# A change to a kernel

A Trainium2 kernel in raw Bass. Each change is traced through the code before it is run; then its result is given, and at the end why.

## The inputs

The reference program's inputs, by name, type and shape:

~~~text
L0_attn_x: float32 [2, 2048, 256]
L0_attn_Wq: float32 [256, 256]
L0_attn_Wk: float32 [256, 256]
L0_attn_Wv: float32 [256, 512]
L0_attn_Wg: float32 [256, 512]
L0_attn_Wgk1: float32 [256, 16]
L0_attn_Wgk2: float32 [16, 256]
L0_attn_bgk2: float32 [256]
L0_attn_Wo: float32 [512, 256]
L0_attn_g_norm_weight: float32 [128]
L0_ffn_Wr: float32 [256, 8]
L0_ffn_W1: float32 [8, 256, 384]
L0_ffn_W2: float32 [8, 384, 256]
L0_ffn_W3: float32 [8, 256, 384]
L1_attn_ln_gamma: float32 [256]
L1_attn_ln_beta: float32 [256]
L1_attn_W_in: float32 [256, 1024]
L1_attn_conv_w: float32 [512, 1, 4]
L1_attn_conv_b: float32 [512]
L1_attn_A_log: float32 [16]
L1_attn_B_mat: float32 [16, 512]
L1_attn_C_mat: float32 [512, 16]
L1_attn_D_vec: float32 [512]
L1_attn_Wd: float32 [512, 512]
L1_attn_bd: float32 [512]
L1_attn_W_out: float32 [512, 256]
L1_ffn_Wq: float32 [2048, 256]
L1_ffn_keys: float32 [8, 128, 2, 128]
L1_ffn_W_in: float32 [512, 256]
L1_ffn_W_out: float32 [256, 512]
L1_ffn_in_a: float32 [4096, 256]
L1_ffn_in_b: float32 [4096, 512]
L1_ffn_out_a: float32 [4096, 512]
L1_ffn_out_b: float32 [4096, 256]
L2_attn_W_ret: float32 [256, 256]
L2_attn_b_ret: float32 [256]
L2_attn_ln1_scale: float32 [256]
L2_attn_ln1_bias: float32 [256]
L2_attn_W1: float32 [256, 1024]
L2_attn_b1: float32 [1024]
L2_attn_W2: float32 [1024, 256]
L2_attn_b2: float32 [256]
L2_attn_ln2_scale: float32 [256]
L2_attn_ln2_bias: float32 [256]
L2_ffn_k0: bool [512, 1024]
L2_ffn_k1: bool [1024, 1024]
L2_ffn_k2: bool [1024, 256]
L2_ffn_s0: float32 []
L2_ffn_s1: float32 []
L2_ffn_s2: float32 []
L3_attn_q_proj_weight: float32 [256, 256]
L3_attn_k_proj_weight: float32 [256, 256]
L3_attn_v_proj_weight: float32 [256, 256]
L3_attn_o_proj_weight: float32 [256, 256]
L3_ffn_theta: float32 [256, 256]
L3_ffn_phi: float32 [256, 256]
L3_ffn_theta_noise: float32 [256, 256]
L3_ffn_phi_noise: float32 [256, 256]
~~~

## The kernel

This version passes the check below. Parts that the changes do not touch are left out, as marked.

~~~python
from contextlib import ExitStack
import concourse.bass as bass
from concourse import mybir
ALU = mybir.AluOpType
ACT = mybir.ActivationFunctionType
F32 = mybir.dt.float32
F32R = mybir.dt.float32r
BF16 = mybir.dt.bfloat16
U32 = mybir.dt.uint32
I32 = mybir.dt.int32
U8 = mybir.dt.uint8
AX = mybir.AxisListType
T = 4096
NB = 8
BW = 512
# ... lines 16 to 19 left out
class Step:
    def __init__(self, sem, by=1):
        self.sem, self.by, self.n, self.at, self.known = sem, by, 0, {}, False
    def tick(self, *key):
        self.n += self.by
        self.at[key] = self.n
        return self.sem, self.by
    def has(self, *key):
        if not self.known or any(isinstance(k, int) and k < 0 for k in key):
            return self.sem, self.at.get(key, 0) if self.known else 0
        return self.sem, self.at[key]
    def now(self):
        return self.sem, self.n
    def total(self):
        return self.sem, max(self.at.values(), default=0)
class Stage:
    def __init__(self, sem, name):
        self.pe, self.dve, self.act, self.pool = (Step(sem(f"{name}_{e}")) for e in ("pe", "dve", "act", "pool"))
    def steps(self):
        return [self.pe, self.dve, self.act, self.pool]
class Banks:
    def __init__(self, tiles):
        self.tiles, self.slot, self.before, self.empty = tiles, {}, {}, {}
        self.restart()
    def restart(self):
        self.i, self.last, self.kept = 0, [None] * len(self.tiles), [None] * len(self.tiles)
    def fill(self, *key, keep=False):
        n = len(self.tiles)
        i = next((self.i + j) % n for j in range(n) if self.kept[(self.i + j) % n] is None)
        self.i = i + 1
        self.slot[key], self.before[key], self.last[i] = i, self.last[i], key
        if keep:
            self.kept[i] = key
        return self.tiles[i]
    def unkeep(self, *key):
        self.kept[self.slot[key]] = None
    def freed(self, *key):
        return [s.has(*k) for s, k in self.empty.get(self.before[key], [])]
    def tile(self, *key):
        return self.tiles[self.slot.get(key, 0)]
    def emptied(self, step, *key):
        if (step, key) not in self.empty.setdefault(key, []):
            self.empty[key].append((step, key))
        return step.tick(*key)
class Mute:
    def then_inc(self, *_):
        return self
def silent(*_, **__):
    return Mute()
class Engine:
    def __init__(self, eng, ops):
        self.eng, self.seen = eng, {}
        (self.matmul, self.transpose, self.tensor_tensor, self.tensor_scalar, self.scalar_tensor_tensor,
         self.tensor_copy, self.reciprocal, self.memset, self.max, self.max_index, self.tensor_tensor_scan,
         self.tensor_tensor_reduce, self.tensor_reduce, self.activation, self.affine_select, self.iota,
         self.indirect_dma_start, self.dma_start, self.preload_act_table_set) = ops
    def wait_ge(self, sem, value):
        if self.eng is not None and value > self.seen.get(id(sem), 0):
            self.seen[id(sem)] = value
            self.eng.wait_ge(sem, value)
    def wait_all(self, waits):
        for sem, value in waits:
            self.wait_ge(sem, value)
# ... lines 83 to 100 left out
def weave(*gens):
    live = [[g, w, 0.0] for g, w in gens]
    while live:
        live.sort(key=lambda e: e[2])
        e = live[0]
        try:
            next(e[0])
            e[2] += e[1]
        except StopIteration:
            live.remove(e)
def chain(pe, out, pairs, start=True, stop=True):
    for i, (w, x) in enumerate(pairs):
        m = pe.matmul(out, w, x, start=start and i == 0, stop=stop and i == len(pairs) - 1, skip_group_check=True)
    return m
def build(nc, d, out):
    ctx = ExitStack()
    with ctx:
# ... lines 118 to 135 left out
        PS = [PAIR[i // 2][:, i % 2, :] for i in range(8)]
        xT = sb("xT", [128, 2, T])
        xn = sb("xn", [128, 2, T])
# ... lines 139 to 143 left out
        rstd = [sb(f"rstd{i}", [128, 8]) for i in range(4)]
# ... lines 145 to 150 left out
        def both(t, n):
            return t[:, :, n * BW:(n + 1) * BW]
# ... lines 153 to 176 left out
        def pe_norm(pe, S, ps, key, src, ready, sq, rs):
            p = ps.fill(*key, "mu")
            pe.wait_ge(*K.dve.has("ones"))
            pe.wait_all(ready)
            pe.wait_all(ps.freed(*key, "mu"))
            chain(pe, p[:, :], [(onesm[:, :], src[:, k, :]) for k in range(2)]).then_inc(*S.pe.tick(*key, "mu"))
            yield
            p = ps.fill(*key, "var")
            pe.wait_ge(*S.act.has(*key, "sq"))
            pe.wait_all(ps.freed(*key, "var"))
            for c in range(4):
                m = chain(pe, p[:, c:c + 1], [(sq[:, k, c * 128:(c + 1) * 128], onesm[:, 0:1]) for k in range(2)])
            m.then_inc(*S.pe.tick(*key, "var"))
            yield
            p = ps.fill(*key, "bc")
            pe.wait_ge(*K.pool.has("ident"))
            pe.wait_ge(*S.dve.has(*key, "rstd"))
            pe.wait_all(ps.freed(*key, "bc"))
            for c in range(4):
                m = chain(pe, p[:, c * 128:(c + 1) * 128], [(rs[:, 4 + c:5 + c].broadcast_to([128, 128]), ident[:, :])])
            m.then_inc(*S.pe.tick(*key, "bc"))
        def dve_norm(dve, S, ps, key, src, xa, xa_free, rs, scale_bias=None, dst=None, dst_free=()):
            p = ps.tile(*key, "mu")
            dve.wait_all(xa_free)
            dve.wait_ge(*S.pe.has(*key, "mu"))
            dve.tensor_tensor(xa, src, p[:, None, :].broadcast_to([128, 2, BW]), ALU.subtract).then_inc(
                *ps.emptied(S.dve, *key, "mu"))
            yield
            dve.wait_ge(*S.act.has(*key, "var"))
            dve.reciprocal(rs[:, 4:8], rs[:, 0:4]).then_inc(*S.dve.tick(*key, "rstd"))
            yield
            p = ps.tile(*key, "bc")
            dve.wait_ge(*S.dve.has(*key, "mu"))
            dve.wait_ge(*S.pe.has(*key, "bc"))
            dve.tensor_tensor(xa, xa, p[:, None, :].broadcast_to([128, 2, BW]), ALU.mult).then_inc(
                *ps.emptied(S.dve, *key, "bc"))
            if scale_bias is not None:
                s_, b_ = scale_bias
                dve.wait_ge(*S.dve.has(*key, "bc"))
                dve.wait_all(dst_free)
                for k in range(2):
                    v = dve.tensor_scalar(dst[:, k, :], xa[:, k, :], s_[:, k:k + 1], b_[:, k:k + 1], ALU.mult, ALU.add)
                v.then_inc(*S.dve.tick(*key, "out"))
        def act_norm(act, S, ps, key, xa, sq, sq_free, rs, rs_free):
            act.wait_all(sq_free)
            act.wait_ge(*S.dve.has(*key, "mu"))
            act.activation(sq, xa, ACT.Square).then_inc(*S.act.tick(*key, "sq"))
            yield
            p = ps.tile(*key, "var")
            act.wait_all(rs_free)
            act.wait_ge(*S.pe.has(*key, "var"))
            act.activation(rs[:, 0:4], p[:, 0:4], ACT.Sqrt, bias=epsc[:, 0:1]).then_inc(*ps.emptied(S.act, *key, "var"))
            yield
# ... lines 230 to 260 left out
        def layer0():
            TILES = 2 * T // 128 + 7
            NC = T // 128
            NXS, NGY = 6, 8
# ... lines 265 to 277 left out
            S_ = sb("S", [128, 2, 128])
# ... lines 279 to 285 left out
            at = sb("at", [128, 4, 128])
# ... lines 287 to 310 left out
            xs = [sb(f"xs{i}", [128, 256]) for i in range(NXS)]
# ... lines 312 to 336 left out
            def x_ln(n):
                return LN.dve.has(n, "bc")
# ... lines 339 to 366 left out
            def pe_attn(pe):
                pe.wait_ge(*W0.total())
                for n in range(NB):
# ... lines 370 to 386 left out
                    for c in range(4):
# ... lines 388 to 403 left out
                        for h in (0, 2, 1, 3):
                            hs = slice(64 * (h % 2), 64 * (h % 2) + 64)
# ... lines 406 to 520 left out
            def dve_attn(dve):
                for n in range(NB):
# ... lines 523 to 557 left out
                    for c in range(4):
# ... lines 559 to 564 left out
                        for h in range(4):
                            hs = slice(64 * (h % 2), 64 * (h % 2) + 64)
# ... lines 567 to 581 left out
                        for j in range(2):
                            for h in range(2):
                                hs = slice(64 * h, 64 * h + 64)
# ... lines 585 to 612 left out
                dve.tensor_copy(lg[:, :, :].rearrange("p a b -> p (a b)"), psf.tile("gate")[:, 0:256]).then_inc(
                    *psf.emptied(FF.dve, "gate"))
# ... lines 615 to 730 left out
            def act_attn(act):
                for n in range(NB):
# ... lines 733 to 752 left out
                    for c in range(4):
# ... lines 754 to 756 left out
                        act.activation(vt[c % 2][:, :], psa.tile("v", n, c)[:, :], ACT.Copy).then_inc(
# ... lines 758 to 762 left out
                        act.activation(ob[:, :, c * 128:(c + 1) * 128], psa.tile("o", n, c)[:, :].rearrange("p (h t) -> p h t", h=4),
                                       ACT.Copy).then_inc(*psa.emptied(AT.act, "o", n, c))
                    yield
                    for h in range(4):
                        if h % 2 == 0:
# ... lines 768 to 771 left out
                            for i in (h, h + 1):
                                act.wait_ge(*(AT.dve.has("gated", n, i - 2) if i > 1 else AT.dve.has("k", n, 1)))
                                act.wait_ge(*AT.pe.has("g", n, i))
                                act.activation(gsil[i % 2][:, :], psa.tile("g", n, i)[:, :], ACT.Silu).then_inc(
# ... lines 776 to 781 left out
                            for i in (h, h + 1):
                                act.wait_ge(*AT.act.has("ms", n, i))
                                act.activation(rms[i % 2][:, :], rms[i % 2][:, :], ACT.Exp, scale=-0.5).then_inc(
# ... lines 785 to 787 left out
            def act_route(act):
# ... lines 789 to 795 left out
                act.activation(w8[:, 1, :], w8[:, 0, :], ACT.Exp).then_inc(*FF.act.tick("w1"))
            def act_moe(act):
                yield from delay(BEFORE)
                def columns(i):
                    act.wait_ge(*FF.pe.has("g", i - 2))
                    act.wait_ge(*FF.pe.has("xT", i))
                    act.activation(xsT[i % 2][:, :, :].rearrange("p a b -> p (a b)"), psf.tile("xT", i)[:, 0:256],
                                   ACT.Copy).then_inc(*psf.emptied(FF.act, "xT", i))
                columns(0)
                for i in range(TILES):
# ... lines 806 to 809 left out
                    act.activation(sil[i % 2][:, :, :].rearrange("p a b -> p (a b)"), psf.tile("h", i)[:, 0:384],
                                   ACT.Silu).then_inc(*psf.emptied(FF.act, "h", i))
# ... lines 812 to 821 left out
            def pool_moe(pool):
# ... lines 823 to 827 left out
                pool.wait_ge(*ZERO.total())
# ... lines 829 to 837 left out
                pool.wait_ge(*SCAT.total())
# ... lines 839 to 848 left out
                for y in YSO:
                    pool.wait_ge(*y.total())
                def back(c):
                    pool.wait_ge(*FF.pe.has("moe", c - NGY))
                    pool.wait_ge(*FF.dve.has("both", c - NGY))
# ... lines 854 to 860 left out
                yield from delay(AFTER - AFTER // 2)
# ... lines 862 to 866 left out
            def pool(pool):
# ... lines 868 to 883 left out
                for _ in pool_moe(pool):
# ... lines 885 to 887 left out
        def layer1():
# ... lines 889 to 891 left out
            Wi = sb("mWi", [128, 2, 1024])
            Wd = sb("mWd", [128, 4, 512])
            Wu = sb("mWo", [128, 4, 256])
            Bm = sb("mB", [128, 4, 16])
            Cm = sb("mC", [16, 512])
            Al = sb("mA", [16, 1])
            vec = sb("vec1", [128, 32])
            cw = sb("mcw", [128, 4, 4])
# ... lines 900 to 902 left out
            xsb = sb("xsb", [128, 4, 3 + BW])
            u = sb("u", [128, 4, BW])
            bg = [sb(f"bg{i}", [128, 2, BW]) for i in range(2)]
            sA = sb("sA", [16, 1])
            o16 = sb("o16", [128, 16])
            tm = [sb(f"tm{i}", [128, BW]) for i in range(4)]
            dl = sb("dl", [16, BW])
            Bx = hs = sb("Bx", [16, BW])
            hl = sb("hl", [16, 1])
# ... lines 912 to 927 left out
            gam, bet, cvb, bd, Dv = vec[:, 0:2], vec[:, 2:4], vec[:, 4:8], vec[:, 8:12], vec[:, 12:16]
            NT = 32
            W1K, W1M, W1P = load("w1k"), load("w1m"), load("w1p")
            GAT = [[load(f"g{half}{h}") for h in range(8)] for half in range(2)]
            LN, SW, MA, PR = stage("ln1"), stage("keys"), stage("mamba"), stage("peer")
            psm, psk = banks(PS[0:3]), banks(PS[3:8])
            pe_all, dve_all, act_all = norm_all(LN, psm, [bg[0][:, :, :], bg[1][:, :, :], u[:, 0:2, :], u[:, 2:4, :]],
                                                lambda n: [])
            names = ("ln1", "keys", "mamba", "peer")
            def x_ln(n):
                return LN.dve.has(n, "bc")
            def sp(sp):
                sp.dma_start(WqK, d["pWq"]).then_inc(*W1K.tick("pWq"))
                sp.dma_start(keys, d["keys"]).then_inc(*W1K.tick("keys"))
                for t_, n_ in ((Wi, "mWi"), (Wd, "mWd"), (Wu, "mWo"), (Bm, "mB"), (cw, "mcw")):
                    sp.dma_start(t_[:, :, :], d[n_]).then_inc(*W1M.tick(n_))
                for t_, n_ in ((Cm, "mC"), (Al, "mA"), (vec, "vec1")):
                    sp.dma_start(t_[:, :], d[n_]).then_inc(*W1M.tick(n_))
# ... lines 946 to 948 left out
            def pe_keys(pe):
                for _ in range(10):
                    yield
                pe.wait_ge(*W1K.total())
# ... lines 953 to 961 left out
            def act_keys(act):
                for _ in range(10):
                    yield
                for kk in range(2):
                    for g in range(4):
                        act.wait_ge(*SW.pe.has("ws", kk, g))
                        act.activation(WS[:, kk, g * 512:(g + 1) * 512], psk.tile("ws", kk, g)[:, :], ACT.Copy).then_inc(
                            *psk.emptied(SW.act, "ws", kk, g))
                        yield
# ... lines 971 to 1029 stand in the diff
                for g in range(4):
                    p = psk.fill("rt", t, g)
                    pe.wait_ge(*SW.act.has("ws", 1, g))
                    pe.wait_all(psk.freed("rt", t, g))
                    chain(pe, p[:, :], [(xn[:, k, ts], WS[:, k, g * 512:(g + 1) * 512]) for k in range(2)]).then_inc(
                        *PR.pe.tick("rt", t, g))
                    yield
            def pe_peer(pe):
                for t in range(2):
                    yield from pe_route(pe, t)
                def first_half(t):
# ... lines 1041 to 1043 left out
                    for k in range(2):
                        m = pe.transpose(p[:, k * 128:(k + 1) * 128], xn[:, k, ts], ident[:, :])
                    m.then_inc(*PR.pe.tick("xt", t))
                    p = psk.fill("hid", t)
                    pe.wait_ge(*W1P.total())
                    pe.wait_all(psk.freed("hid", t))
                    chain(pe, p[:, :], [(xn[:, k, ts], Pi[:, k, :]) for k in range(2)]).then_inc(*PR.pe.tick("hid", t))
                def finish(t):
# ... lines 1052 to 1054 left out
                    for m in range(2):
                        ms = slice(m * 128, (m + 1) * 128)
                        chain(pe, p[:, ms], [(Po[:, k, ms], hgT[:, k * 128:(k + 1) * 128]) for k in range(4)], stop=False)
# ... lines 1058 to 1062 left out
                for t in range(NT):
                    for _ in range(3):
# ... lines 1065 to 1067 left out
                    for _ in range(4):
                        yield
                    for i, _ in enumerate(pe_route(pe, t + 2) if t + 2 < NT else iter(range(4))):
# ... lines 1071 to 1079 left out
                    for _ in range(4):
                        yield
                    if t + 1 < NT:
                        first_half(t + 1)
                    yield
# ... lines 1085 to 1160 stand in the diff
                        dve.tensor_tensor(blk(xT, m, n), blk(xT, m, n), psm.tile("mamba", n, m)[:, :], ALU.add).then_inc(
                            *x_add(psm, n, "mamba", n, m))
# ... lines 1163 to 1169 stand in the diff
                    dve.wait_ge(*PR.dve.has("gt", t - 1))
                    dve.wait_ge(*PR.pe.has("rt", t, g))
                    dve.wait_ge(*PR.dve.has("mx0"))
                    dve.tensor_reduce(mx[:, 4 * g:4 * g + 4, 0], p[:, :].rearrange("p (i k) -> p i k", i=4), AX.X, ALU.max).then_inc(
# ... lines 1174 to 1191 left out
            def dve_peer(dve):
                dve.memset(mx[:, :, :], NEG).then_inc(*PR.dve.tick("mx0"))
                for t in range(2):
                    yield from dve_route(dve, t)
                for t in range(NT):
                    ts = slice(t * 128, (t + 1) * 128)
                    gt_ = gte[t % 3]
                    for h in range(8):
# ... lines 1200 to 1202 left out
                        dve.tensor_tensor_reduce(out=GA[:, h, 0:256], in0=xt_[:, :], in1=GA[:, h, 0:256], scale=1.0,
# ... lines 1204 to 1223 left out
                    for i, _ in enumerate(dve_route(dve, t + 2) if t + 2 < NT else iter(range(4))):
# ... lines 1225 to 1229 left out
                    for h in range(8):
# ... lines 1231 to 1233 left out
                        dve.tensor_tensor_reduce(out=GB[:, h, 0:512], in0=hg[:, :], in1=GB[:, h, 0:512], scale=1.0,
# ... lines 1235 to 1244 left out
                dve.wait_ge(*PR.pe.has("oacc", t, 1, 7))
                dve.wait_ge(*x_before(t // 4))
                dve.tensor_tensor(xT[:, :, ts], xT[:, :, ts], psk.tile("peer", t)[:, 0:256].rearrange("p (m t) -> p m t", m=2),
                                  ALU.add).then_inc(*x_add(psk, t // 4, "peer", t))
# ... lines 1249 to 1282 stand in the diff
                        act.wait_ge(*MA.act.has("abs", n, i))
# ... lines 1284 to 1306 stand in the diff
                def first_half(t):
                    act.wait_ge(*PR.dve.has("lin", t - 1, 7))
                    act.wait_ge(*PR.pe.has("xt", t))
                    act.activation(xt_[:, :], psk.tile("xt", t)[:, 0:256], ACT.Copy).then_inc(*psk.emptied(PR.act, "xt", t))
                def diagonals(t):
                    act.wait_ge(*PR.dve.has("lout", t))
                    act.wait_ge(*PR.pe.has("hgT", t))
                    for h in range(8):
                        act.wait_ge(*PR.pe.has("oacc", t - 1, 1, h))
                        act.activation(dg[h], ident[:, :], ACT.Copy, scale=lin[:, 8 + h:9 + h]).then_inc(*PR.act.tick("dg", t, h))
                first_half(0)
                for t in range(NT):
                    yield
                    if t:
                        diagonals(t - 1)
                    yield
                    for _ in range(4):
                        yield
                    act.wait_ge(*PR.pe.has("oacc", t - 1, 1, 7))
                    act.wait_ge(*PR.dve.has("hacc", t, 7))
                    act.activation(hg[:, :], hacc[:, :], ACT.Gelu).then_inc(*PR.act.tick("hg", t))
                    yield
                    for i in range(5):
                        yield
                    act.wait_ge(*PR.pe.has("hgT", t))
                    act.activation(hgT[:, :], psk.tile("hgT", t)[:, :], ACT.Copy).then_inc(*psk.emptied(PR.act, "hgT", t))
                    for _ in range(4):
                        yield
                    if t + 1 < NT:
                        first_half(t + 1)
                    yield
                diagonals(NT - 1)
            def act(act):
                act_all(act, act_keys(act))
                act.wait_ge(*W1M.total())
# ... lines 1342 to 1348 stand in the diff
                                        in_offset=bass.IndirectOffsetOnAxis(ap=idx[t % 3][:, h:h + 1], axis=0),
                                        bounds_check=4095, oob_is_err=False).then_inc(*GAT[half][h].tick(t))
            def pool(pool):
                pool.wait_ge(*LN.pe.total())
                pool.wait_ge(*SW.pe.total())
# ... lines 1354 to 1364 left out
        def layer2():
# ... lines 1366 to 1388 left out
            LN, SG, RT, BN = stage("ln2"), stage("signs"), stage("reten"), stage("binary")
# ... lines 1390 to 1393 left out
            def x_ln(n):
                return LN.dve.has(n, "bc")
# ... lines 1396 to 1405 left out
            def dve_signs(dve):
                f_ = fa[:, 4, :]
                for _ in range(2):
                    yield
                dve.wait_ge(*WK0.total())
                for k in range(2):
                    for hf in range(2):
                        cs = slice(hf * 512, (hf + 1) * 512)
                        dve.wait_ge(*SG.dve.now())
# ... lines 1415 to 1419 left out
                for _ in range(3):
                    yield
                dve.wait_ge(*WK1.total())
# ... lines 1423 to 1426 left out
                for _ in range(3):
                    yield
                dve.wait_ge(*WK2.total())
                dve.tensor_scalar(K2[:, :, :], raw[:, 0:2, :].rearrange("p a (b c) -> p (a b) c", b=4), 2.0, -1.0, ALU.mult,
                                  ALU.add).then_inc(*SG.dve.tick("K2"))
            def no_signs():
                for _ in range(2 + 4 + 3 + 4 + 3):
                    yield
            def pe_reten(pe):
                pe.wait_ge(*W2R.total())
                for n in range(NB):
                    for m in range(2):
                        p = psr.fill("sig", n, m)
                        pe.wait_ge(*x_ln(n))
                        pe.wait_all(psr.freed("sig", n, m))
                        chain(pe, p[:, :], [(Wr[:, k, m * 128:(m + 1) * 128], blk(xn, k, n)) for k in range(2)]).then_inc(
                            *RT.pe.tick("sig", n, m))
                    yield
                    yield from pe_norm(pe, RT, psr, ("n1", n), e_, [RT.dve.has("e", n, 1)], bh[1], rstd[0])
                    yield
                    before = None
                    for m in range(9):
                        if m < 8:
# ... lines 1450 to 1452 left out
                            chain(pe, p[:, :], [(W1[:, k, m * 128:(m + 1) * 128], h_[:, k, :]) for k in range(2)]).then_inc(
# ... lines 1454 to 1466 left out
                    yield from pe_norm(pe, RT, psr, ("n2", n), e_, [RT.dve.has("y", n, 1)], bh[1], rstd[1])
# ... lines 1468 to 1470 left out
            def pe_binary(pe):
                for n in range(NB):
                    for m in range(8):
# ... lines 1474 to 1478 left out
                        chain(pe, p[:, :], [q for k in range(2) for q in pairs(K0[:, k, ms], xa[:, 0, k, :], xa[:, 1, k, :])]).then_inc(
# ... lines 1480 to 1509 left out
            def dve_reten(dve):
                for n in range(NB):
                    for m in range(2):
# ... lines 1513 to 1519 left out
                        dve.wait_ge(*RT.dve.has("scan", n, m))
                        dve.tensor_copy(rl[:, m:m + 1], sig[:, BW - 1:BW]).then_inc(*RT.dve.tick("rl", n, m))
                        dve.wait_ge(*RT.dve.has("rl", n, m))
                        dve.wait_ge(*x_ln(n))
# ... lines 1524 to 1543 left out
                    dve.tensor_tensor(both(xT, n), both(xT, n), h_, ALU.add).then_inc(*x_add(None, n, "reten", n))
                    yield
            def dve_binary(dve):
                def split_x(n):
                    dve.wait_ge(*x_ln(n))
                    dve.wait_ge(*BN.pe.has("f1", n - 1, 7))
                    dve.tensor_copy(xa[:, 0, :, :], both(xn, n)).then_inc(*BN.dve.tick("xa", n))
# ... lines 1551 to 1580 left out
            def act_reten(act):
                act.wait_ge(*SG.dve.has("K2"))
                for n in range(NB):
# ... lines 1584 to 1592 left out
                    for m in range(8):
                        act.wait_ge(*RT.pe.has("y", *((n, m - 2) if m > 1 else (n - 1, m + 6))))
                        act.wait_ge(*RT.pe.has("f", n, m))
                        act.activation(fa[:, 3 + m % 2, :], psr.tile("f", n, m)[:, :], ACT.Gelu_apprx_tanh,
                                       bias=b1[:, m:m + 1]).then_inc(*psr.emptied(RT.act, "f", n, m))
# ... lines 1598 to 1642 left out
        def layer3():
# ... lines 1644 to 1712 left out
            class Tail:
                def __init__(self):
                    self.gen = iter(())
# ... lines 1716 to 2207 left out
        def _(eng):
            pe_program(tensor_engine(nc, eng))
        @block.vector
        def _(eng):
            dve_program(vector_engine(nc, eng))
        @block.scalar
        def _(eng):
            act_program(scalar_engine(nc, eng))
        @block.gpsimd
        def _(eng):
            pool_program(pool_engine(nc, eng))
        @block.sync
        def _(eng):
# ... lines 2221 to 2287 left out
~~~

## The check

Each version is built for the chip and then run in the instruction-level simulator with its race detector on. The run must end, and the outputs must be finite and agree with the reference within bounds. A version can fail by a data race, a semaphore race, a deadlock, NaN or inf, wrong values, a read of memory that it has not written, or a refusal by the build. The simulator fills memory that was never written with NaN and refuses most reads of bytes that still belong to an earlier tile. The race detector takes semaphore waits and drains, with what follows from them, as order. Queue order serves between TensorE's matmuls and transposes, except in the row-tile case below; on another engine it does not order a compute instruction's write after an earlier compute instruction's read, whatever the distance. It also counts as data races, when nothing orders them, two engines on one PSUM bank and 32-partition quadrant, reads included; two matmuls from different row tiles of one tiling mode into one bank and quadrant; and two Pool instructions in which different Q7 cores both read or both write the same 16 partitions, the cores being counted from each operand's start partition. A wait on an engine's compute instruction covers its earlier compute instructions. Most reads of SBUF or PSUM bytes last written under another tensor's name are refused, padding included.

## Change 1, to the kernel above

~~~diff
--- before.py
+++ after.py
@@ -971,59 +971,79 @@
             def no_keys():
                 for _ in range(18):
                     yield
+            SLOTS = 29
+            class Slots:
+                def __init__(self):
+                    self.now = 0
+                def to(self, slot):
+                    while self.now < slot:
+                        self.now += 1
+                        yield
             def pe_mamba(pe):
                 pe.wait_ge(*W1M.total())
-                for n in range(NB):
-                    hn = bg[0]
-                    yield from pe_norm(pe, MA, psm, ("n", n), both(xn, n), [x_ln(n)], bg[1], rstd[0])
-                    yield
-                    for i in range(4):
-                        p = psm.fill("xs", n, i)
-                        pe.wait_ge(*MA.dve.has("n", n, "out"))
-                        pe.wait_all(psm.freed("xs", n, i))
-                        chain(pe, p[:, :], [(Wi[:, k, i * 128:(i + 1) * 128], hn[:, k, :]) for k in range(2)]).then_inc(
-                            *MA.pe.tick("xs", n, i))
-                        yield
-                    p = psm.fill("B", n)
-                    pe.wait_ge(*MA.act.has("u", n, 3))
-                    pe.wait_all(psm.freed("B", n))
-                    chain(pe, p[0:16, :], [(Bm[:, k, :], u[:, k, :]) for k in range(4)]).then_inc(*MA.pe.tick("B", n))
-                    for i in range(4):
-                        p = psm.fill("d", n, i)
-                        pe.wait_all(psm.freed("d", n, i))
-                        chain(pe, p[:, :], [(Wd[:, k, i * 128:(i + 1) * 128], u[:, k, :]) for k in range(4)]).then_inc(
-                            *MA.pe.tick("d", n, i))
-                        yield
-                        if i == 0:
-                            pd = psm.fill("delta", n, keep=True)
-                            pe.wait_ge(*MA.dve.has("o16"))
-                            pe.wait_all(psm.freed("delta", n))
-                        pe.wait_ge(*MA.dve.has("d", n, i))
-                        chain(pe, pd[0:16, :], [(o16[:, :], tm[relu_slot[i]][:, :])], start=i == 0, stop=False).then_inc(
-                            *MA.pe.tick("relu", n, i))
-                    yield
-                    pe.wait_ge(*MA.act.has("lnp", n))
-                    chain(pe, pd[0:16, :], [(o16[:, :], tm[0][:, :])], start=False).then_inc(*MA.pe.tick("delta", n))
-                    psm.unkeep("delta", n)
-                    yield
-                    for i in range(4):
-                        p = psm.fill("c", n, i)
-                        pe.wait_ge(*MA.dve.has("scan", n))
-                        pe.wait_all(psm.freed("c", n, i))
-                        pe.matmul(p[:, :], Cm[:, i * 128:(i + 1) * 128], hs[:, :], start=True, stop=True).then_inc(
-                            *MA.pe.tick("c", n, i))
-                        p = psm.fill("gate", n, i)
-                        pe.wait_all(psm.freed("gate", n, i))
-                        chain(pe, p[:, :], [(Wi[:, k, 512 + i * 128:512 + (i + 1) * 128], hn[:, k, :])
-                                            for k in range(2)]).then_inc(*MA.pe.tick("gate", n, i))
-                        yield
+                def out_of(n):
                     for m in range(2):
                         p = psm.fill("mamba", n, m)
                         pe.wait_ge(*MA.dve.has("y", n, 3))
                         pe.wait_all(psm.freed("mamba", n, m))
                         chain(pe, p[:, :], [(Wu[:, k, m * 128:(m + 1) * 128], u[:, k, :]) for k in range(4)]).then_inc(
                             *MA.pe.tick("out", n, m))
-                    yield
+                for n in range(NB):
+                    hn, at = bg[0], Slots()
+                    for slot, _ in enumerate(pe_norm(pe, MA, psm, ("n", n), both(xn, n), [x_ln(n)], bg[1], rstd[0])):
+                        yield from at.to((2, 4)[slot])
+                        if n and slot == 0:
+                            out_of(n - 1)
+                    for i in range(4):
+                        yield from at.to(6 + i)
+                        p = psm.fill("xs", n, i)
+                        pe.wait_ge(*MA.dve.has("n", n, "out"))
+                        pe.wait_all(psm.freed("xs", n, i))
+                        chain(pe, p[:, :], [(Wi[:, k, i * 128:(i + 1) * 128], hn[:, k, :]) for k in range(2)]).then_inc(
+                            *MA.pe.tick("xs", n, i))
+                    yield from at.to(13)
+                    p = psm.fill("B", n)
+                    pe.wait_ge(*MA.act.has("u", n, 3))
+                    pe.wait_all(psm.freed("B", n))
+                    chain(pe, p[0:16, :], [(Bm[:, k, :], u[:, k, :]) for k in range(4)]).then_inc(*MA.pe.tick("B", n))
+                    for i in range(6):
+                        yield from at.to(13 + i)
+                        if i < 4:
+                            p = psm.fill("d", n, i)
+                            pe.wait_all(psm.freed("d", n, i))
+                            chain(pe, p[:, :], [(Wd[:, k, i * 128:(i + 1) * 128], u[:, k, :]) for k in range(4)]).then_inc(
+                                *MA.pe.tick("d", n, i))
+                        if i == 2:
+                            pd = psm.fill("delta", n, keep=True)
+                            pe.wait_ge(*MA.dve.has("o16"))
+                            pe.wait_all(psm.freed("delta", n))
+                        if i > 1:
+                            pe.wait_ge(*MA.dve.has("d", n, i - 2))
+                            chain(pe, pd[0:16, :], [(o16[:, :], tm[relu_slot[i - 2]][:, :])], start=i == 2, stop=False).then_inc(
+                                *MA.pe.tick("relu", n, i - 2))
+                    def gate(i):
+                        p = psm.fill("gate", n, i)
+                        pe.wait_all(psm.freed("gate", n, i))
+                        chain(pe, p[:, :], [(Wi[:, k, 512 + i * 128:512 + (i + 1) * 128], hn[:, k, :])
+                                            for k in range(2)]).then_inc(*MA.pe.tick("gate", n, i))
+                    yield from at.to(19)
+                    gate(0)
+                    yield from at.to(20)
+                    pe.wait_ge(*MA.act.has("lnp", n))
+                    chain(pe, pd[0:16, :], [(o16[:, :], tm[0][:, :])], start=False).then_inc(*MA.pe.tick("delta", n))
+                    psm.unkeep("delta", n)
+                    for i in range(1, 4):
+                        yield from at.to(20 + i)
+                        gate(i)
+                    for i in range(4):
+                        yield from at.to(24 + max(i - 1, 0))
+                        p = psm.fill("c", n, i)
+                        pe.wait_ge(*MA.dve.has("scan", n))
+                        pe.wait_all(psm.freed("c", n, i))
+                        pe.matmul(p[:, :], Cm[:, i * 128:(i + 1) * 128], hs[:, :], start=True, stop=True).then_inc(
+                            *MA.pe.tick("c", n, i))
+                    yield from at.to(SLOTS)
+                out_of(NB - 1)
             def pe_route(pe, t):
                 ts = slice(t * 128, (t + 1) * 128)
                 pe.wait_ge(*x_ln(t // 4))
@@ -1085,76 +1105,19 @@
                 finish(NT - 1)
             def pe(pe):
                 pe_all(pe, pe_keys(pe))
-                weave((pe_mamba(pe), 3.8), (pe_peer(pe), 1.0))
+                weave((pe_mamba(pe), 2.36), (pe_peer(pe), 1.0))
                 layer_end(pe, *names)
             exp_slot, relu_slot, gate_slot = (0, 2, 1, 3), (1, 3, 2, 1), (2, 3, 1, 0)
             def dve_mamba(dve):
-                for n in range(NB):
-                    dve.wait_ge(*W1M.total())
-                    yield from dve_norm(dve, MA, psm, ("n", n), both(xn, n), bg[0][:, :, :],
-                                        [x_ln(n), MA.pe.has("gate", n - 1, 3)], rstd[0], (gam, bet), bg[0])
-                    yield
-                    if n % 4 == 0:
-                        dve.wait_ge(*MA.dve.has("conv", n - 1, 3))
-                        dve.memset(xsb[:, :, 0:3], 0.0).then_inc(*MA.dve.tick("halo", n))
-                    else:
-                        dve.wait_ge(*MA.dve.has("conv", n - 1, 3))
-                        dve.tensor_copy(xsb[:, :, 0:3], xsb[:, :, BW:BW + 3]).then_inc(*MA.dve.tick("halo", n))
-                    for i in range(4):
-                        dve.wait_ge(*MA.act.has("xs", n, i))
-                        for k in range(3):
-                            if k:
-                                dve.wait_ge(*MA.dve.has(f"conv{k - 1}", n, i))
-                            dve.scalar_tensor_tensor(out=tm[i][:, :], in0=xsb[:, i, k:k + BW], scalar=cw[:, i, k:k + 1],
-                                                     in1=tm[i][:, :], op0=ALU.mult, op1=ALU.add).then_inc(
-                                *MA.dve.tick(f"conv{k}" if k < 2 else "conv", n, i))
-                        yield
-                    for i in range(4):
-                        e1, e2 = tm[exp_slot[i]], tm[relu_slot[i]]
-                        dve.wait_ge(*MA.act.has("abs", n, i))
-                        if i == 0:
-                            dve.wait_ge(*MA.act.has("u", n, 3))
-                        if i == 1:
-                            dve.wait_ge(*MA.act.has("u", n, 3))
-                        if i == 2:
-                            dve.wait_ge(*MA.dve.has("prod", n, 1))
-                        if i == 3:
-                            dve.wait_ge(*MA.act.has("exp", n, 2))
-                            dve.wait_ge(*MA.dve.has("prod", n, 2))
-                        dve.tensor_scalar(e2[:, :], psm.tile("d", n, i)[:, :], bd[:, i:i + 1], 0.0, ALU.add, ALU.max).then_inc(
-                            *psm.emptied(MA.dve, "d", n, i))
-                        yield
-                        dve.wait_ge(*MA.act.has("exp", n, i))
-                        if i == 0:
-                            dve.tensor_scalar(tm[0][:, :], tm[0][:, :], 1.0, None, ALU.add).then_inc(*MA.dve.tick("prod", n, i))
-                        else:
-                            dve.wait_ge(*MA.dve.has("prod", n, i - 1))
-                            dve.scalar_tensor_tensor(out=tm[0][:, :], in0=e1[:, :], scalar=1.0, in1=tm[0][:, :],
-                                                     op0=ALU.add, op1=ALU.mult).then_inc(*MA.dve.tick("prod", n, i))
-                    yield
-                    dve.wait_ge(*MA.dve.has("scan", n - 1))
-                    dve.wait_ge(*MA.pe.has("delta", n))
-                    dve.tensor_copy(dl[:, :], psm.tile("delta", n)[0:16, :]).then_inc(*psm.emptied(MA.dve, "delta", n))
-                    dve.wait_ge(*MA.dve.has("delta", n))
-                    dve.wait_ge(*MA.act.has("B", n))
-                    dve.tensor_tensor(Bx[:, :], Bx[:, :], dl[:, :], ALU.mult).then_inc(*MA.dve.tick("Bx", n))
-                    dve.wait_ge(*MA.dve.has("Bx", n))
-                    dve.wait_ge(*MA.act.has("expA", n))
-                    dve.wait_ge(*MA.dve.has("carry", n - 1))
-                    dve.tensor_tensor_scan(hs[:, :], dl[:, :], Bx[:, :], 0.0 if n % 4 == 0 else hl[:, 0:1], ALU.mult,
-                                           ALU.add).then_inc(*MA.dve.tick("scan", n))
-                    dve.wait_ge(*MA.dve.has("scan", n))
-                    dve.tensor_copy(hl[:, 0:1], hs[:, BW - 1:BW]).then_inc(*MA.dve.tick("carry", n))
-                    yield
-                    for i in range(4):
-                        dve.wait_ge(*MA.pe.has("c", n, i))
-                        dve.scalar_tensor_tensor(out=u[:, i, :], in0=u[:, i, :], scalar=Dv[:, i:i + 1],
-                                                 in1=psm.tile("c", n, i)[:, :], op0=ALU.mult, op1=ALU.add).then_inc(
-                            *psm.emptied(MA.dve, "c", n, i))
-                        dve.wait_ge(*MA.dve.has("c", n, i))
-                        dve.wait_ge(*MA.act.has("gate", n, i))
-                        dve.tensor_tensor(u[:, i, :], u[:, i, :], tm[gate_slot[i]][:, :], ALU.mult).then_inc(*MA.dve.tick("y", n, i))
-                        yield
+                def gated(n, i):
+                    dve.wait_ge(*MA.pe.has("c", n, i))
+                    dve.scalar_tensor_tensor(out=u[:, i, :], in0=u[:, i, :], scalar=Dv[:, i:i + 1],
+                                             in1=psm.tile("c", n, i)[:, :], op0=ALU.mult, op1=ALU.add).then_inc(
+                        *psm.emptied(MA.dve, "c", n, i))
+                    dve.wait_ge(*MA.dve.has("c", n, i))
+                    dve.wait_ge(*MA.act.has("gate", n, i))
+                    dve.tensor_tensor(u[:, i, :], u[:, i, :], tm[gate_slot[i]][:, :], ALU.mult).then_inc(*MA.dve.tick("y", n, i))
+                def out_of(n):
                     for m in range(2):
                         dve.wait_ge(*MA.pe.has("out", n, m))
                         dve.wait_ge(*x_before(n))
@@ -1163,7 +1126,65 @@
                         dve.wait_ge(*x_before(n))
                         dve.tensor_tensor(blk(xT, m, n), blk(xT, m, n), blk(xn, m, n), ALU.add).then_inc(
                             *x_add(None, n, "mamba", "residual", n, m))
-                    yield
+                dve.wait_ge(*W1M.total())
+                for n in range(NB):
+                    at = Slots()
+                    yield from at.to(1)
+                    for slot, _ in enumerate(dve_norm(dve, MA, psm, ("n", n), both(xn, n), bg[0][:, :, :],
+                                                      [x_ln(n), MA.pe.has("gate", n - 1, 3)], rstd[0], (gam, bet), bg[0])):
+                        yield from at.to((3, 5)[slot])
+                        if n and slot == 0:
+                            out_of(n - 1)
+                    yield from at.to(8)
+                    dve.wait_ge(*MA.dve.has("conv", n - 1, 3))
+                    if n % 4 == 0:
+                        dve.memset(xsb[:, :, 0:3], 0.0).then_inc(*MA.dve.tick("halo", n))
+                    else:
+                        dve.tensor_copy(xsb[:, :, 0:3], xsb[:, :, BW:BW + 3]).then_inc(*MA.dve.tick("halo", n))
+                    for i in range(4):
+                        yield from at.to(8 + i)
+                        dve.wait_ge(*MA.act.has("xs", n, i))
+                        for k in range(3):
+                            if k:
+                                dve.wait_ge(*MA.dve.has(f"conv{k - 1}", n, i))
+                            dve.scalar_tensor_tensor(out=tm[i][:, :], in0=xsb[:, i, k:k + BW], scalar=cw[:, i, k:k + 1],
+                                                     in1=tm[i][:, :], op0=ALU.mult, op1=ALU.add).then_inc(
+                                *MA.dve.tick(f"conv{k}" if k < 2 else "conv", n, i))
+                    for i in range(5):
+                        yield from at.to(14 + i)
+                        if i == 1:
+                            dve.wait_ge(*MA.act.has("exp", n, 0))
+                            dve.tensor_scalar(tm[0][:, :], tm[0][:, :], 1.0, None, ALU.add).then_inc(*MA.dve.tick("prod", n, 0))
+                        elif i > 1:
+                            dve.wait_ge(*MA.act.has("exp", n, i - 1))
+                            dve.wait_ge(*MA.dve.has("prod", n, i - 2))
+                            dve.scalar_tensor_tensor(out=tm[0][:, :], in0=tm[exp_slot[i - 1]][:, :], scalar=1.0, in1=tm[0][:, :],
+                                                     op0=ALU.add, op1=ALU.mult).then_inc(*MA.dve.tick("prod", n, i - 1))
+                        if i < 4:
+                            dve.wait_ge(*MA.act.has("abs", n, i))
+                            dve.wait_ge(*(MA.act.has("u", n, 3) if i < 2 else MA.dve.has("prod", n, i - 1)))
+                            dve.tensor_scalar(tm[relu_slot[i]][:, :], psm.tile("d", n, i)[:, :], bd[:, i:i + 1], 0.0, ALU.add,
+                                              ALU.max).then_inc(*psm.emptied(MA.dve, "d", n, i))
+                    yield from at.to(21)
+                    dve.wait_ge(*MA.dve.has("scan", n - 1))
+                    dve.wait_ge(*MA.pe.has("delta", n))
+                    dve.tensor_copy(dl[:, :], psm.tile("delta", n)[0:16, :]).then_inc(*psm.emptied(MA.dve, "delta", n))
+                    dve.wait_ge(*MA.dve.has("delta", n))
+                    dve.wait_ge(*MA.act.has("B", n))
+                    dve.tensor_tensor(Bx[:, :], Bx[:, :], dl[:, :], ALU.mult).then_inc(*MA.dve.tick("Bx", n))
+                    yield from at.to(23)
+                    dve.wait_ge(*MA.dve.has("Bx", n))
+                    dve.wait_ge(*MA.act.has("expA", n))
+                    dve.wait_ge(*MA.dve.has("carry", n - 1))
+                    dve.tensor_tensor_scan(hs[:, :], dl[:, :], Bx[:, :], 0.0 if n % 4 == 0 else hl[:, 0:1], ALU.mult,
+                                           ALU.add).then_inc(*MA.dve.tick("scan", n))
+                    dve.wait_ge(*MA.dve.has("scan", n))
+                    dve.tensor_copy(hl[:, 0:1], hs[:, BW - 1:BW]).then_inc(*MA.dve.tick("carry", n))
+                    for i in range(4):
+                        yield from at.to(25 + i)
+                        gated(n, i)
+                    yield from at.to(SLOTS)
+                out_of(NB - 1)
             def dve_route(dve, t):
                 for g in range(4):
                     p = psk.tile("rt", t, g)
@@ -1249,34 +1270,38 @@
             def dve(dve):
                 dve_all(dve, no_keys())
                 dve.memset(o16[:, :], 1.0 / 512.0).then_inc(*MA.dve.tick("o16"))
-                weave((dve_mamba(dve), 3.8), (dve_peer(dve), 1.0))
+                weave((dve_mamba(dve), 2.36), (dve_peer(dve), 1.0))
                 layer_end(dve, *names)
             def act_mamba(act):
                 for n in range(NB):
-                    yield from act_norm(act, MA, psm, ("n", n), bg[0][:, :, :], bg[1][:, :, :], [MA.pe.has("n", n - 1, "var")],
-                                        rstd[0], [MA.pe.has("n", n - 1, "bc")])
-                    yield
+                    at = Slots()
+                    yield from at.to(1)
+                    for slot, _ in enumerate(act_norm(act, MA, psm, ("n", n), bg[0][:, :, :], bg[1][:, :, :],
+                                                      [MA.pe.has("n", n - 1, "var")], rstd[0], [MA.pe.has("n", n - 1, "bc")])):
+                        yield from at.to((2, 3)[slot])
+                    for i in range(6):
+                        yield from at.to(7 + i)
+                        if i < 4:
+                            act.wait_ge(*MA.dve.has("halo", n))
+                            act.wait_ge(*MA.pe.has("xs", n, i))
+                            act.wait_ge(*MA.dve.has("y", n - 1, gate_slot.index(i)))
+                            act.activation(xsb[:, i, 3:3 + BW], psm.tile("xs", n, i)[:, :], ACT.Copy)
+                            act.activation(tm[i][:, :], psm.tile("xs", n, i)[:, :], ACT.Identity, bias=cvb[:, i:i + 1],
+                                           scale=cw[:, i, 3:4]).then_inc(*psm.emptied(MA.act, "xs", n, i))
+                        if i > 1:
+                            act.wait_ge(*MA.pe.has("out", n - 1, 1))
+                            act.wait_ge(*MA.dve.has("conv", n, i - 2))
+                            act.activation(u[:, i - 2, :], tm[i - 2][:, :], ACT.Silu).then_inc(*MA.act.tick("u", n, i - 2))
                     for i in range(4):
-                        act.wait_ge(*MA.dve.has("halo", n))
-                        act.wait_ge(*MA.pe.has("xs", n, i))
-                        act.wait_ge(*MA.dve.has("y", n - 1, gate_slot.index(i)))
-                        act.activation(xsb[:, i, 3:3 + BW], psm.tile("xs", n, i)[:, :], ACT.Copy)
-                        act.activation(tm[i][:, :], psm.tile("xs", n, i)[:, :], ACT.Identity, bias=cvb[:, i:i + 1],
-                                       scale=cw[:, i, 3:4]).then_inc(*psm.emptied(MA.act, "xs", n, i))
-                        act.wait_ge(*MA.pe.has("out", n - 1, 1))
-                        act.wait_ge(*MA.dve.has("conv", n, i))
-                        act.activation(u[:, i, :], tm[i][:, :], ACT.Silu).then_inc(*MA.act.tick("u", n, i))
-                        yield
-                    act.wait_ge(*MA.pe.has("c", n - 1, 3))
-                    act.wait_ge(*MA.dve.has("carry", n - 1))
-                    act.wait_ge(*MA.pe.has("B", n))
-                    act.activation(Bx[:, :], psm.tile("B", n)[0:16, :], ACT.Copy).then_inc(*psm.emptied(MA.act, "B", n))
-                    for i in range(4):
+                        yield from at.to(14 + i)
+                        if i == 0:
+                            act.wait_ge(*MA.pe.has("c", n - 1, 3))
+                            act.wait_ge(*MA.dve.has("carry", n - 1))
+                            act.wait_ge(*MA.pe.has("B", n))
+                            act.activation(Bx[:, :], psm.tile("B", n)[0:16, :], ACT.Copy).then_inc(*psm.emptied(MA.act, "B", n))
                         e1 = tm[exp_slot[i]]
-                        if i == 2:
-                            act.wait_ge(*MA.pe.has("relu", n, 0))
-                        if i == 3:
-                            act.wait_ge(*MA.pe.has("relu", n, 1))
+                        if i > 1:
+                            act.wait_ge(*MA.pe.has("relu", n, i - 2))
                         act.wait_ge(*MA.pe.has("d", n, i))
                         act.activation(e1[:, :], psm.tile("d", n, i)[:, :], ACT.Abs, bias=bd[:, i:i + 1]).then_inc(
                             *MA.act.tick("abs", n, i))
@@ -1284,23 +1309,22 @@
                         if i == 0:
                             act.preload_act_table_set(LN_EXP)
                         act.activation(e1[:, :], e1[:, :], ACT.Exp, scale=-1.0).then_inc(*MA.act.tick("exp", n, i))
-                        yield
+                    yield from at.to(19)
                     act.wait_ge(*MA.dve.has("prod", n, 3))
                     act.preload_act_table_set(LN_EXP)
                     act.activation(tm[0][:, :], tm[0][:, :], ACT.Ln).then_inc(*MA.act.tick("lnp", n))
-                    yield
-                    act.wait_ge(*MA.act.has("A"))
-                    act.wait_ge(*MA.dve.has("Bx", n))
-                    act.activation(dl[:, :], dl[:, :], ACT.Exp, scale=sA[:, 0:1]).then_inc(*MA.act.tick("expA", n))
-                    yield
                     for i in range(4):
+                        yield from at.to((20, 22, 23, 24)[i])
+                        if i == 1:
+                            act.wait_ge(*MA.act.has("A"))
+                            act.wait_ge(*MA.dve.has("Bx", n))
+                            act.activation(dl[:, :], dl[:, :], ACT.Exp, scale=sA[:, 0:1]).then_inc(*MA.act.tick("expA", n))
                         act.wait_ge(*(MA.pe.has("relu", n, 2), MA.dve.has("prod", n, 3), MA.pe.has("relu", n, 3),
                                       MA.pe.has("delta", n))[i])
                         act.wait_ge(*MA.pe.has("gate", n, i))
                         act.activation(tm[gate_slot[i]][:, :], psm.tile("gate", n, i)[:, :], ACT.Silu).then_inc(
                             *psm.emptied(MA.act, "gate", n, i))
-                        yield
-                    yield
+                    yield from at.to(SLOTS)
             def act_peer(act):
                 for _ in range(8):
                     yield
@@ -1342,7 +1366,7 @@
                 act.activation(sA[:, :], Al[:, :], ACT.Exp).then_inc(*MA.act.tick("A0"))
                 act.wait_ge(*MA.act.has("A0"))
                 act.activation(sA[:, :], sA[:, :], ACT.Copy, scale=-1.0).then_inc(*MA.act.tick("A"))
-                weave((act_mamba(act), 3.8), (act_peer(act), 1.0))
+                weave((act_mamba(act), 2.36), (act_peer(act), 1.0))
                 layer_end(act, *names)
             def gather(pool, half, t, h):
                 pool.indirect_dma_start(out=(GA, GB)[half][:, h, :], out_offset=None, in_=d[f"tab{half}"],
~~~

### Trace

1. The diff, in order.
 - `pe_mamba`: adds `Slots` (29 per block). `out_of(n - 1)` moves after `mu` of block n, relu matmuls lag their `d` by two slots, gates go before `c`. It touches the three banks of `psm`.
 - `pe`, `dve`, `act`: weave weight 3.8 becomes 2.36.
 - `dve_mamba`: `gated` and `out_of` become helpers. `prod` lags by one slot. `W1M` is waited on once. It touches `bg[0]`, `xsb`, `tm`, `dl`, `Bx`, `hl`, `u`, `xT`.
 - `act_mamba`: Silu into `u` lags by two slots, and `expA` goes between gate 0 and gate 1.

2. Do all engines count the same slots? The inner yields of the norm generators are consumed by `enumerate`; only `at.to` yields outward. `pe_norm` has two yields against `(2, 4)`, `dve_norm` two against `(3, 5)`, and `act_norm` shows two against `(2, 3)`. No tuple index overruns. Each engine yields 29 times per block, so slot s of block n falls at weave time (29n+s)·2.36 on each.

3. Bank rotation by hand, block 0: mu 0, var 1, bc 2, xs 0,1,2,0, B 1, d0 2, d1 0, d2 1, delta 2 (kept), d3 0, gate0 1. `unkeep` precedes `gate(1)`, so gate1 takes 2, then gate2 0, gate3 1, c0 2, c1 0, c2 1, c3 2. Block 1: mu 0 (after c1), mamba0 1 (after c2), mamba1 2 (after c3), var 0, bc 1, xs0 2. Only d3 and gate0 are filled while delta is kept, so no fill lands on the accumulating bank. A block adds 23 fills; the rotation shifts by two and the predecessors stay the same in middle and last blocks.

4. Does every reuse wait on all readers? A `d` bank is read by ACT (Abs) and DVE. DVE waits `abs` before its read, so `emptied(MA.dve, "d")` covers both and keeps the two off one bank. gate0 waits for d2, gate1 for DVE's copy of delta, gate2 for d3, gate3 for gate0's Silu. c0, c1, c2 wait for the Silus of gates 1, 2, 3, and c3 for `gated(n, 0)`. `start=i == 2` is relu 0, and the last delta matmul uses `start=False`. The group stays whole.

5. Are the `tm` slots safe? ACT writes `tm[i]` for xs after `y` at `gate_slot.index(i)`: 3, 2, 0, 1 for slots 0 to 3. Abs 0 and 1 overwrite slots 0 and 2, which ACT's own Silu read. Queue order does not serve there, but `MA.pe.has("d", n, i)` does: PE waited on `u` 3 before B and d. DVE's d0 and d1 write slots 1 and 3 after `u` 3. d2 writes slot 2 after prod 1 read exp 1. d3 writes slot 1 after prod 2, and prod 2 waited on exp 2, which waited on relu 0. Abs 3 writes slot 3 after relu 1. The dropped explicit wait on `exp` 2 is inside prod 2.

6. The late slots: gate 0 writes `tm[2]` after relu 2, and ACT already waited on prod 3 for Ln. Gate 1 writes `tm[3]` after prod 3. Gate 2 writes `tm[1]` after relu 3. Gate 3 writes `tm[0]` after the delta matmul. All readers are covered.

7. The carried buffers. `bg[0]` for block n+1 is written after `gate(n, 3)`, which follows all xs matmuls; its waits on `var` and `bc` of the previous block protect `bg[1]` and `rstd[0]`. `u` is rewritten after `out(n - 1, 1)`. `dl` waits for scan n-1, `Bx` for c 3 and carry n-1, `hl` for the scan that reads it. `halo` waits for conv 3 of n-1, and ACT waits for `halo`. The residual reads `xn` of block n-1, which the new norm of block n does not write. The `xT` additions keep `x_before`.

8. Deadlock: list the edges by slot. DVE mu 1 needs PE 0; PE out 2 needs y 28 of the previous block; DVE out 3 needs PE 2; PE bc 4 needs rstd and mamba0 freed at 3; xs 6 needs DVE 5. PE B 13 needs ACT u 3 at 12. d2 at 15 needs ACT's B copy at 14, and delta needs DVE d0 at 14. ACT abs 2 at 16 needs relu 0 at 15. relu 3 at 18 needs d3 at 17. Ln 19 needs prod 18; delta 20 needs Ln. gate1 at 21 needs DVE's copy at 21, which needs delta at 20. expA 22 needs Bx 21; scan 23 needs expA; c 24 needs scan and Silus at 22 and 23. c2 at 25 needs Silu at 24, c3 at 26 needs DVE 25. All point backwards or stay in one slot without a cycle.

9. One edge points forward: ACT at slot 7 waits for `halo`, which DVE issues at slot 8. DVE's own slot 8 halo needs only old conv, then conv 0 needs ACT's xs 0. In isolation this is no cycle. Does the peer stream close one? It would need a DVE peer step in (29n+7)·2.36 to (29n+8)·2.36 that waits for an ACT peer step in the same window.

10. ACT's peer steps per t start at 8+17t: diagonals at offset 1, Gelu at 6, hgT copy at 12, `first_half` at 16. The windows are 17–18 for n=0 (offsets 9, 10), 222–224 for n=3 (10 to 12), 496–497 for n=7 (12, 13). Gelu at 6 lies before every window and `first_half` after. Only the hgT copy can lie inside. It feeds `finish` on PE and the peer addition, which need the completed tile; the visible route steps on DVE wait for `rt` and `gt`. Whether an `rt` bank follows hgT is in omitted lines; nothing printed closes a cycle.

11. The end: `out_of(NB - 1)` runs on PE and DVE after slot 232, with `y(7, 3)` issued before. ACT needs nothing more. Each engine increments only its own stage semaphore, so no wait can be met by a different engine's increments. Exp after Silu changes table order only; inputs and operands are the same.

12. Weighing: buffers and banks are covered in first, middle and last blocks. The riskiest new access is ACT's xs at slot 7 waiting on the halo of slot 8. It is met because `halo` itself waits only on `conv` of n-1, and the printed peer steps in the window need no later ACT work. The remaining doubt is a deadlock through omitted peer lines; the forecast is a pass.

Verdict before the run: it passes the check (chance of passing: 83 in 100).

### Result

The version passed the check.

## Why change 1 passed

A near version failed with a data race:

~~~text
PsumBankConflict: PSUM bank conflict (core 0): DVE READ(ps1) and the earlier Activation READ(ps1) both use PSUM bank 2, partitions 0-31, and nothing orders them: the earlier instruction is Activation instruction #570 and engine DVE is only synchronized with Activation instructions through #567.
Prior Instruction I-28408 : ACT Activation wait:S[mamba_pe]>=9 out=[dt.float32@tm0_set:[[512, 128], [1, 512]]] in=[dt.float32@ps1_set:[[1024, 128], [1, 512]], dt.float32@vec1_set+8:[[32, 128], [1, 1]], 1, 0] func=ActivationFunctionType.Abs  update:S[mamba_act]++1
[cut]
~~~

From that version to this one:

~~~diff
--- before.py
+++ after.py
@@ -1162,5 +1162,5 @@
                                                      op0=ALU.add, op1=ALU.mult).then_inc(*MA.dve.tick("prod", n, i - 1))
                         if i < 4:
-                            dve.wait_ge(*MA.pe.has("d", n, i))
+                            dve.wait_ge(*MA.act.has("abs", n, i))
                             dve.wait_ge(*(MA.act.has("u", n, 3) if i < 2 else MA.dve.has("prod", n, i - 1)))
                             dve.tensor_scalar(tm[relu_slot[i]][:, :], psm.tile("d", n, i)[:, :], bd[:, i:i + 1], 0.0, ALU.add,
@@ -1305,6 +1305,6 @@
                         act.wait_ge(*MA.pe.has("d", n, i))
                         act.activation(e1[:, :], psm.tile("d", n, i)[:, :], ACT.Abs, bias=bd[:, i:i + 1]).then_inc(
-                            *psm.emptied(MA.act, "d", n, i))
-                        act.wait_ge(*MA.act.has("d", n, i))
+                            *MA.act.tick("abs", n, i))
+                        act.wait_ge(*MA.act.has("abs", n, i))
                         if i == 0:
                             act.preload_act_table_set(LN_EXP)
~~~

The place most easily broken is the `d` bank, which two engines read: ACT with `ACT.Abs` and DVE with the `ALU.max` `tensor_scalar`. `dve.wait_ge(*MA.act.has("abs", n, i))` puts the DVE read after the ACT read. ACT ticks `"abs"` on the Abs itself, and DVE alone calls `psm.emptied(MA.dve, "d", n, i)`, so the next fill of that bank also follows both reads.

The near version let DVE wait only for `MA.pe.has("d", n, i)`, beside a `u` or `prod` wait that does not cover that tile's Abs, so nothing ordered the two reads after the matmul. Its message names ACT #570, an Abs from `ps1` into `tm0`, waiting for `S[mamba_pe]>=9`. In block 0 the PE ticks are mu 1, var 2, bc 3, xs 4 to 7, B 8 and d0 9. The fill order puts d0 in tile 2, which matches bank 2. DVE was synchronized only through #567. The DVE instruction has no printed id; it is likely the d0 relu.

The deciding rule stands in the check and the message: two engines on one PSUM bank and 32-partition quadrant need an order, reads included. The Trainium skill's PSUM page agrees and reports wrong data for colliding reads on trn2. A chip run of either version is not run. The kernel before the change had the same `abs` wait.

The trace in hindsight. The forecast was right. Step 4 decided it: "DVE waits `abs` before its read" closes both the bank conflict and the bank's reuse, and the near version's message confirms that this wait is needed. Step 3's "A block adds 23 fills" is true from block 1 on; block 0 has 21, having no mamba fills. The banks it lists are right, and d0 in tile 2 agrees with the message. Step 12 gives the halo wait as the riskiest access, while the near version broke at the `d` bank. Steps 9 and 10 recount correctly (17 peer steps per t; the hgT copy is the only ACT peer work inside any window) but rest on left-out peer lines. The pass settles that deadlock doubt for the simulator.

To carry over. When work on a PSUM tile with readers on two engines is rescheduled, check that one reader waits for the other, and not merely for the matmul, and that the bank's release covers both reads.
